# A change to a kernel

A Trainium2 kernel in raw Bass. Each change is traced through the code before it is run; then its result is given, and at the end why.

## The inputs

From the reference program:

~~~python
kernel_name = 'mk_perceiver_d1_seqx_r2_258c3a'
~~~

The reference program's inputs, by name, type and shape:

~~~text
x: float32 [16, 64, 512]
ctx_1024: float32 [16, 1601, 512]
mask_BxSxS2_ik1: int32 [16, 64, 1601]
L0_xattn_gamma: float32 [512]
L0_xattn_beta: float32 [512]
L0_attn_W_qkv: float32 [1536, 512]
L0_attn_W_out: float32 [512, 512]
L0_ffn_router_w: float32 [8, 512]
L0_ffn_expert_w1: float32 [8, 2048, 512]
L0_ffn_expert_w2: float32 [8, 512, 2048]
~~~

## The kernel

This version passes the check below. Parts that the changes do not touch are left out, as marked.

~~~python
from contextlib import ExitStack
import concourse.bass as bass
from concourse import mybir
ALU = mybir.AluOpType
ACT = mybir.ActivationFunctionType
AX = mybir.AxisListType
F32 = mybir.dt.float32
F32R = mybir.dt.float32r
I32 = mybir.dt.int32
P = 128
BATCH, SEQ, D = 16, 64, 512
T = 1601
TILES = BATCH * SEQ // P
KC = D // P
BLK = 512
CHUNKS = -(-T // P)
T_REST = T - (CHUNKS - 1) * P
NBLK = -(-T // BLK)
EXPERTS, FFN = 8, 2048
FB = FFN // BLK
FC = FFN // P
WB, WBLK = 2 * FB, KC * BLK
TOP_K = 2
TOKENS = TILES * P
SLOTS = (TOP_K * TOKENS + EXPERTS * (P - 1)) // P
ROOM = TOKENS // P
PLACES = EXPERTS * ROOM + 1
# ... lines 28 to 35 left out
C_ID, C_TRI, C_ONE, C_ME, C_SPARE, C_EXP = 0, P, 2 * P, 3 * P, 3 * P + 1, 3 * P + 2
C_ROOM = C_EXP + EXPERTS
C_SLOT = C_ROOM + EXPERTS
C_END = C_SLOT + SLOTS * EXPERTS
LOADED_TURNED = 3
# ... lines 41 to 48 stand in the diff
            yield which, 0, n
    for kind in ("xq", "rest0", "rest1", "qr"):
        yield kind, 0, 0
# ... lines 52 to 71 stand in the diff
    i = FILL[kind, t, n]
    return ACTS[i], ACTS[:i + 1].count(ACTS[i])
def bank_at(kind, t, n=0):
    return NBLK + FILL[kind, t, n] % BANKS
def bank_before(kind, t, n=0):
    i = FILL[kind, t, n]
    return copied_at(*FILLS[i - BANKS]) if i >= BANKS else None
def scored_at(j, blk):
    return j * (NBLK - 1) + blk + 1
def summed_at(j, blk):
    return j * NBLK + PV_ORDER.index(blk) + 1
class Steps:
    def __init__(self, engine, semaphore):
        self.engine, self.semaphore, self.before, self.n = engine, semaphore, 0, 0
# ... lines 86 to 91 left out
        self.before, self.n, self.per_turn = turn * per_turn + self.start, 0, per_turn
    def leave(self, turns):
        assert self.n == self.per_turn, self.n
        self.before, self.n = self.start + turns * self.per_turn, 0
def build(nc, x, ctx_in, ctx_turned, mask, gamma, beta, w_qkv, w_out, w_router, w1, w2, consts, acc):
    tokens_x = nc.dram_tensor("tokens_x", (TOKENS + P, D), F32, kind="Internal").ap()
    slots_m = nc.dram_tensor("slots_m", (PLACES * P, ROW), F32, kind="Internal").ap()
    with ExitStack() as stack:
# ... lines 100 to 106 left out
        route = sb("route", [P, 1100])
        zeros = sb("zeros", [P, D])
        row_no = sb("row_no", [P, PLACES], I32)[:]
        with nc.sbuf_tensor("arena", [P, 45704], F32) as arena:
# ... lines 111 to 134 left out
        ones = cst[:, C_ONE:C_ONE + P]
# ... lines 136 to 143 left out
        xn = arena[:, 4096:4608]
        xnT = view(4608, KC, P)
        gT = view(5120, KC, P)
        uu = arena[:, 5632:6144]
        xr = [arena[:, 6144 + i * D:6144 + (i + 1) * D] for i in range(2)]
        xrT = view(7168, KC, P)
# ... lines 150 to 162 left out
        xq = arena[:, 40064:40064 + D]
# ... lines 164 to 172 left out
        w_raw = [w_raw_space[:, b, :] for b in range(WB)]
# ... lines 174 to 183 left out
        at = [0]
        def rt(*dims):
            n = dims[0] * (dims[1] if len(dims) == 2 else 1)
            a = route[:, at[0]:at[0] + n]
            at[0] += n
            return a.rearrange("p (a b) -> p a b", a=dims[0]) if len(dims) == 2 else a
        logit, logit2, tmp, rank = rt(EXPERTS), rt(EXPERTS), rt(EXPERTS), rt(EXPERTS)
        picks = [rt(TOP_K, EXPERTS) for _ in range(2)]
# ... lines 192 to 198 stand in the diff
        meta = [rt(TOP_K, ROW) for _ in range(2)]
        meta_i = [m.bitcast(I32) for m in meta]
        ahead = [rt(ROW) for _ in range(2)]
        gm = [rt(2) for _ in range(2)]
        cnt_i, cnt_r = rt(EXPERTS).bitcast(I32), rt(EXPERTS).bitcast(I32)
        lots, ends = rt(EXPERTS), rt(EXPERTS + 1)
        past, before_f, weighed = rt(SLOTS, EXPERTS), rt(SLOTS), rt(SLOTS, EXPERTS)
# ... lines 206 to 211 stand in the diff
        x_in, x1_in, x_rest_in, cst_in, gb_in = sem("x_in"), sem("x1_in"), sem("x_rest_in"), sem("cst_in"), sem("gb_in")
        wq_in, wk_in, wv_in, wo_in, rw_in = sem("wq_in"), sem("wk_in"), sem("wv_in"), sem("wo_in"), sem("rw_in")
        ctx_here = [sem(f"ctx_here{b}") for b in range(NBLK - 1)]
        ctxT_here = [sem(f"ctxT_here{b}") for b in range(NBLK - 1)]
        rest_here = [sem(f"rest_here{i}") for i in range(RESTS)]
        mask_in = sem("mask_in")
        v_own, p_own = sem("v_own"), sem("p_own")
        xq_ready = sem("xq_ready")
        filled = sem("filled")
        copied = {True: sem("copied_by_act"), False: sem("copied_by_dve")}
# ... lines 222 to 226 left out
        pv_block = sem("pv_block")
# ... lines 228 to 236 left out
        picked, ratio_ready = sem("picked"), sem("ratio_ready")
        pos_ready = sem("pos_ready")
        sent, acc_set = sem("sent"), sem("acc_set")
        count_done, slot_ready = sem("count_done"), sem("slot_ready")
# ... lines 241 to 245 left out
        raw_here = [sem(f"raw_here{b}") for b in range(WB)]
# ... lines 247 to 255 left out
        def load_block(eng, e, b):
            w, n = (w1, b) if b < FB else (w2, b - FB)
            eng.dma_start(w_raw[b], w[bass.ds(e, 1), :, n * WBLK:(n + 1) * WBLK].rearrange("o p n -> p (o n)")
                          ).then_inc(raw_here[b], 16)
        def tile_of(j):
            return res[:, j * D:(j + 1) * D]
        def runs(j):
            return 0 <= j < TILES
# ... lines 264 to 271 left out
        def wait_copied(eng, kind, t, n=0):
            act, count = copied_at(kind, t, n)
            eng.wait_ge(copied[act], count)
        @block.sync
        def _(sp):
            def load_ctx(p, blk):
                if p >= 1:
                    sp.wait_ge(pv_block, summed_at(p - 1, blk))
                for b in range(2):
                    sp.dma_start(ctxb[blk][:, b, :, :],
                                 ctx_in[2 * p + b, blk * BLK:(blk + 1) * BLK, :].rearrange("(c p) d -> p c d", p=P)
                                 ).then_inc(ctx_here[blk], 16)
            def load_rest(p):
                if p >= RESTS:
                    sp.wait_ge(pv_block, summed_at(p - RESTS, NBLK - 1))
                for b in range(2):
                    sp.dma_start(rest[p % RESTS][0:T_REST, b, :], ctx_in[2 * p + b, (CHUNKS - 1) * P:T, :]
                                 ).then_inc(rest_here[p % RESTS], 16)
            def load_turned(p, blk):
                if p >= 1:
                    sp.wait_ge(scored, scored_at(p - 1, blk))
                for b in range(2):
                    sp.dma_start(ctxT[blk][:, b, :, :], ctx_turned[2 * p + b, :, LOADED_TURNED - 1 - blk, :, :]
                                 ).then_inc(ctxT_here[blk], 16)
            def load_mask(p):
                if p >= 1:
                    sp.wait_ge(bound_ready, p)
                sp.dma_start(mask_sb, mask[p * P:(p + 1) * P, :]).then_inc(mask_in, 16)
            def store_sum(t):
                act, count = copied_at("out", t)
                sp.wait_ge(copied[act], count)
                sp.dma_start(acc[t * P:(t + 1) * P, :], tile_of(t)).then_inc(acc_set, 16)
            def store_token(t):
                sp.wait_ge(xn2_ready, t + 1)
                sp.dma_start(tokens_x[t * P:(t + 1) * P, :], xr[t % 2]).then_inc(x_out[t % 2], 16)
            sp.dma_start(res[:, 0:D], x[0:P, :]).then_inc(x_in, 16)
            sp.dma_start(raw_q, w_qkv[:, 0:WBLK].rearrange("p (k h) -> p k h", k=KC)).then_inc(wq_in, 16)
            sp.dma_start(raw_k, w_qkv[:, WBLK:2 * WBLK].rearrange("p (k h) -> p k h", k=KC)).then_inc(wk_in, 16)
            load_rest(0)
            load_mask(0)
            for blk in range(NBLK - 1):
                load_turned(0, blk)
            load_ctx(0, 0)
            load_rest(1)
            sp.wait_ge(filled, filled_at("wk", 0, KC - 1))
            sp.dma_start(raw_v, w_qkv[:, 2 * WBLK:].rearrange("p (k h) -> p k h", k=KC)).then_inc(wv_in, 16)
            sp.dma_start(raw_out, w_out.rearrange("p (k h) -> p k h", k=KC)).then_inc(wo_in, 16)
            load_mask(1)
            load_turned(1, 0)
            sp.wait_ge(zero_set, 2)
            sp.dma_start(slots_m.rearrange("(p s) d -> p s d", p=P), nobody).then_inc(zero_out, 16)
            sp.dma_start(tokens_x[TOKENS:TOKENS + P, :], zeros[:]).then_inc(zero_out, 16)
            sp.dma_start(acc[TOKENS:TOKENS + P, :], zeros[:]).then_inc(acc_set, 16)
            load_turned(1, 1)
            load_turned(1, 2)
            sp.dma_start(res[:, 2 * D:].rearrange("p (t d) -> p t d", d=D),
                         x[2 * P:, :].rearrange("(t p) d -> p t d", p=P)).then_inc(x_rest_in, 16)
            load_rest(2)
            load_mask(2)
# ... lines 331 to 357 stand in the diff
        @block.gpsimd
        def _(pool):
            own = Steps(pool, p_own)
            def bounds(p):
                pool.wait_ge(mask_in, p * 16 + 16)
                if p >= 1:
                    wait_copied(pool, "qr", p - 1)
                carry_pool_waits(pool, own)
                pool.tensor_scalar(bound, mask_sb, 0, MASKED - LIMIT, ALU.is_equal, ALU.mult).then_inc(bound_ready, 1)
            def add_bias(j):
                pool.wait_ge(xq_ready, j + 1)
                carry_pool_waits(pool, own)
                pool.tensor_tensor(tile_of(j), tile_of(j), bet, ALU.add).then_inc(biased, 1)
            def places_kept(t):
                pool.wait_ge(sent, t * (16 * TOP_K))
                if t < TILES:
                    pool.tensor_tensor(small[:, 40 + t:41 + t], small[:, 21:22], small[:, 21:22], ALU.add
                                       ).then_inc(places_free, 1)
            def send(t):
                par = t % 2
                if t >= 1:
                    places_kept(t)
                pool.wait_ge(pos_ready, t + 1)
                carry_pool_waits(pool, own)
                for n in range(TOP_K):
                    where = bass.IndirectOffsetOnAxis(ap=pos[par][:, n:n + 1], axis=0)
                    pool.indirect_dma_start(out=slots_m, out_offset=where, in_=meta[par][:, n, :], in_offset=None
                                            ).then_inc(sent, 16)
            pool.iota(row_no, pattern=[[1, PLACES]], base=0, channel_multiplier=PLACES).then_inc(row_counted, 1)
            own.then_next(pool.memset(small[:, 21:22], 0.0))
            for n in range(2):
                pool.memset(small[:, 24 + n:25 + n], 0.0).then_inc(places_free, 1)
            bounds(0)
            pool.wait_ge(gb_in, 32)
# ... lines 392 to 404 stand in the diff
                row = 0 if isinstance(i, int) and i == 0 else pool.value_load(
                    slot_at[0:1, bass.ds(i, 1)], min_val=0, max_val=(PLACES - 1) * P)
                if not (isinstance(i, int) and i < 2):
                    pool.wait_ge(gate_ready, i - 1)
# ... lines 409 to 420 left out
            def add(i, h, par):
# ... lines 422 to 424 left out
                pool.indirect_dma_start(
                    out=acc, out_offset=bass.IndirectOffsetOnAxis(ap=gm[par].bitcast(I32)[:, 1:2], axis=0),
                    in_=yb[par], in_offset=None, compute_op=ALU.add).then_inc(added[par], 16)
                pool.wait_ge(added[par], h * 16 + 16)
            def slot(i, h, par):
# ... lines 430 to 433 left out
                with pool.If(in_use(pool) > i):
                    add(i, h, par)
                    if not static or i + 2 < SLOTS:
                        keep(par)
            for par in range(2):
                pool.wait_ge(x_out[par], 16 * (TILES // 2))
# ... lines 440 to 444 left out
            pool.wait_ge(acc_set, 16 * (TILES + 1))
# ... lines 446 to 457 left out
        def _(pe):
            att_ps = bank(NBLK - 1)
            def open_fill(kind, t, n=0):
                if (prev := bank_before(kind, t, n)) is not None:
                    act, count = prev
                    pe.wait_ge(copied[act], count)
                return bank(bank_at(kind, t, n))
            def turn_weights(kind, raw, hc):
# ... lines 466 to 468 left out
                mm.then_inc(filled, 1)
            def fold(kind, left, right):
                for m in range(KC):
# ... lines 472 to 475 left out
                    mm.then_inc(filled, 1)
            def turn_rows(kind, t, rows):
# ... lines 478 to 480 left out
                mm.then_inc(filled, 1)
# ... lines 482 to 484 left out
            def turn_rest(p):
                pe.wait_ge(rest_here[p % RESTS], p // RESTS * 32 + 32)
                for b in range(2):
# ... lines 488 to 491 left out
                    mm.then_inc(filled, 1)
            def scores(p, blk):
                if blk == 0:
                    wait_copied(pe, "xq", p)
                pe.wait_ge(ctxT_here[blk], p * 32 + 32)
                if p >= 1:
                    pe.wait_ge(masked, p * 2 if blk >= 2 else p * 2 - 1)
                for k in range(KC):
                    for b in range(2):
                        mm = pe.matmul(bank(blk)[64 * b:64 * b + 64, :], xqT[:, k, 64 * b:64 * b + 64],
                                       ctxT[blk][:, b, k, :], start=(k == 0), stop=(k == KC - 1))
                mm.then_inc(scored, 1)
            def rest_scores(p):
                wait_copied(pe, "rest1", p)
                o = open_fill("qr", p)
                for k in range(KC):
                    for b in range(2):
                        mm = pe.matmul(o[64 * b:64 * b + 64, 0:T_REST], xqT[:, k, 64 * b:64 * b + 64],
                                       ctxT_rest[:, b, k, :], start=(k == 0), stop=(k == KC - 1))
                mm.then_inc(filled, 1)
            def turn_prob(j):
                pe.wait_ge(exp_done, j + 1)
                for n, blk in enumerate(PV_ORDER):
                    o = open_fill("p", j, n)
                    for c in range(4 * blk, min(4 * blk + 4, CHUNKS)):
                        m = P if c < CHUNKS - 1 else T_REST
                        mm = pe.transpose(o[0:m, (c % 4) * P:(c % 4 + 1) * P], prob[:, c * P:c * P + m], ident)
                    mm.then_inc(filled, 1)
            def sums(j, blk):
# ... lines 521 to 524 left out
                if blk < NBLK - 1:
                    pe.wait_ge(ctx_here[blk], j * 32 + 32)
# ... lines 527 to 536 left out
                mm.then_inc(pv_block, 1)
            def turn_first(t):
                pe.wait_ge(xn_ready, t + 1)
                turn_rows("xn", t, xn)
            def keys(t):
                wait_copied(pe, "xn", t)
                o = open_fill("g", t)
                for hc in range(KC):
                    for k in range(KC):
                        mm = pe.matmul(o[:, hc * P:(hc + 1) * P], scores_w[:, k, hc * P:(hc + 1) * P], xnT[:, k, :],
                                       start=(k == 0), stop=(k == KC - 1))
                mm.then_inc(filled, 1)
            def own_scores(t):
                wait_copied(pe, "g", t)
                o = open_fill("s", t)
                for k in range(KC):
                    mm = pe.matmul(o[:, 0:P], gT[:, k, :], xnT[:, k, :], start=(k == 0), stop=(k == KC - 1))
                mm.then_inc(filled, 1)
            def values(t):
                wait_copied(pe, "xn", t)
                o = open_fill("u", t)
                for k in range(KC):
                    mm = pe.matmul(o, xnT[:, k, :], values_w[:, k, :], start=(k == 0), stop=(k == KC - 1))
                mm.then_inc(filled, 1)
            def turn_own_probs(t):
                wait_copied(pe, "s", t)
                o = open_fill("pt", t)
                pe.transpose(o[:, 0:P], pr, ident).then_inc(filled, 1)
            def weigh(t):
                wait_copied(pe, "pt", t)
                wait_copied(pe, "u", t)
                o = open_fill("out", t)
                pe.matmul(o, prT, uu, start=True, stop=True).then_inc(filled, 1)
            def turn_second(t):
                pe.wait_ge(xn2_ready, t + 1)
                turn_rows("xr", t, xr[t % 2])
            def router(t):
                wait_copied(pe, "xr", t)
                if t == 0:
                    pe.wait_ge(rw_in, 16)
                o = open_fill("logit", t)
                for k in range(KC):
                    mm = pe.matmul(o[:, 0:EXPERTS], xrT[:, k, :], rw_sb[:, k, :], start=(k == 0), stop=(k == KC - 1))
                mm.then_inc(filled, 1)
            def ranks(t):
                par = t % 2
# ... lines 583 to 589 stand in the diff
                turn_weights("wq", raw_q, hc)
            pe.wait_ge(wk_in, 16)
            for hc in range(KC):
                turn_weights("wk", raw_k, hc)
            for n in range(KC - 2, KC):
# ... lines 595 to 598 left out
            for blk in range(NBLK - 1):
                scores(0, blk)
            rest_scores(0)
            pe.wait_ge(wv_in, 16)
            for hc in range(KC):
                turn_weights("wv", raw_v, hc)
            pe.wait_ge(wo_in, 16)
            wait_copied(pe, "wv", 0, KC - 1)
# ... lines 607 to 655 stand in the diff
                pe.matmul(out, rows[0], low, start=False, stop=False)
                return pe.matmul(out, rows[1], high, start=False, stop=stop)
            UB, HB, YB, XB = [bank(0), bank(1), bank(2)], [bank(3), bank(4)], [bank(5), bank(6)], bank(7)
            def turn_x(i, h, par):
                pe.wait_ge(x_here[par], h * 16 + 16)
# ... lines 661 to 665 left out
            def up(i, e, par, f):
                pe.wait_ge(w_ready, e * WB + (f + 1))
# ... lines 668 to 680 left out
            def down(i, e, par, f):
                pe.wait_ge(h_ready, i * FB + (f + 1))
                pe.wait_ge(w_ready, e * WB + (FB + f + 1))
# ... lines 684 to 720 left out
        def _(act):
            def copy_fill(kind, t, dst, n=0, shown=None):
                act.wait_ge(filled, filled_at(kind, t, n))
                o = bank(bank_at(kind, t, n))
                act.copy(dst, shown(o) if shown else o).then_inc(copied[True], 1)
            def by_chunk(o):
                return o.rearrange("p (k t) -> p k t", k=KC)
            def copy_query(p):
                act.wait_ge(filled, filled_at("xq", p))
                act.mul(xqT, by_chunk(bank(bank_at("xq", p))), SCALE).then_inc(copied[True], 1)
# ... lines 731 to 733 left out
            def copy_probs(j):
                for n, blk in enumerate(PV_ORDER):
                    if blk < NBLK - 1:
                        copy_fill("p", j, probT[:, 4 * blk:4 * blk + 4, :], n, lambda o: o.rearrange("p (c q) -> p c q", c=4))
                    else:
                        copy_fill("p", j, probT[0:T_REST, CHUNKS - 1, :], n, lambda o: o[0:T_REST, 0:P])
            def exps(j):
                act.wait_ge(negtop_ready, j + 1)
                nc.scalar.activation(prob, prob, ACT.Exp, bias=negtop[:, j % 2:j % 2 + 1], scale=1.0,
                                     accum_out=rowsum[:, j % 2:j % 2 + 1]).then_inc(exp_done, 1)
            def own_exps(t):
                act.wait_ge(top_ready, t + 1)
                if t == 0:
                    act.wait_ge(pr_clear, 1)
                else:
                    act.wait_ge(filled, filled_at("pt", t - 1))
                o = bank(bank_at("s", t))
                for b in range(2):
                    q = slice(64 * b, 64 * b + 64)
                    e = nc.scalar.activation(pr[q, 64 * b:64 * b + 64], o[q, 64 * b:64 * b + 64], ACT.Exp,
                                             bias=own_negtop[q, :], scale=SCALE, accum_out=own_sum[q, :])
                e.then_inc(copied[True], 1)
            def gate_exp(t):
                act.wait_ge(picked, t + 1)
                nc.scalar.activation(ratio[t % 2], ratio[t % 2], ACT.Exp).then_inc(ratio_ready, 1)
            def split_high(e, b):
                act.wait_ge(raw_here[b], e * 16 + 16)
                act.copy(w_high[b], w_raw[b]).then_inc(w_high_ready, 1)
# ... lines 762 to 767 left out
            for kind, dst in (("wq", turned_q), ("wk", turned_k), ("m", scores_w)):
                for n in range(0, KC, 2):
                    copy_fill(kind, 0, dst[:, n, :], n)
            copy_query(0)
            copy_rest(0)
            for n in range(KC):
                copy_fill("wv", 0, turned_v[:, n, :], n)
            exps(0)
            for n in range(KC):
# ... lines 777 to 804 stand in the diff
                act.wait_ge(up_done, i * FB + (f + 1))
                if not (isinstance(i, int) and i == 0):
                    act.wait_ge(h_turned, i * FB + (f - FB + 1))
                nc.scalar.activation(hid[:, f * BLK:(f + 1) * BLK], bank(f % 3), ACT.Gelu).then_inc(gelu_done, 1)
            def high_h(i, f):
# ... lines 810 to 812 left out
                act.copy(h_parts[:, 0, 4 * f:4 * f + 4, :], bank(3 + f % 2).rearrange("p (c t) -> p c t", c=4)
                         ).then_inc(h_high_ready, 1)
            def high_x(i, par):
                act.wait_ge(x_turned, i + 1)
                act.copy(xT_parts[par][0], bank(7).rearrange("p (k t) -> p k t", k=KC)).then_inc(x_high_ready, 1)
            def slot(i, par, last=False):
# ... lines 819 to 822 left out
                def if_first(b):
                    if first is None:
                        split_high(e, b)
                    else:
                        with act.If(first):
                            split_high(e, b)
# ... lines 829 to 831 left out
                if not last:
                    with act.If(after > e):
                        load_block(act, after, 0)
                        load_block(act, after, 1)
# ... lines 836 to 860 left out
            act.wait_ge(res1, TILES)
            act.wait_ge(pv_block, NBLK * TILES)
# ... lines 863 to 877 left out
        def _(dve):
# ... lines 879 to 899 left out
            def copy_fill(kind, n, dst):
                dve.wait_ge(filled, filled_at(kind, 0, n))
                dve.tensor_copy(dst, bank(bank_at(kind, 0, n))).then_inc(copied[False], 1)
            def queries(p):
                dve.wait_ge((x_in, x1_in, x_rest_in)[min(p, 2)], 16)
                if p >= 1:
                    dve.wait_ge(filled, filled_at("xq", p - 1))
                normalize(xq, tile_of(p)).then_inc(xq_ready, 1)
            def softmax(j):
                dve.wait_ge(bound_ready, j + 1)
                if j >= 1:
                    dve.wait_ge(filled, filled_at("p", j - 1, NBLK - 1))
                for a, b, blk in ((0, 2 * BLK, 1), (2 * BLK, 3 * BLK, 2)):
                    dve.wait_ge(scored, scored_at(j, blk))
                    dve.scalar_tensor_tensor(out=prob[:, a:b], in0=bound[:, a:b], scalar=LIMIT, in1=ps[:, a:b],
                                             op0=ALU.add, op1=ALU.min).then_inc(masked, 1)
                dve.wait_ge(filled, filled_at("qr", j))
                dve.scalar_tensor_tensor(out=prob[:, 3 * BLK:T], in0=bound[:, 3 * BLK:T], scalar=LIMIT,
                                         in1=bank(bank_at("qr", j))[:, 0:T_REST], op0=ALU.add, op1=ALU.min
                                         ).then_inc(copied[False], 1)
                dve.wait_ge(masked, j * 2 + 2)
                wait_copied(dve, "qr", j)
                own.then_next(dve.tensor_reduce(top, prob, AX.X, ALU.max))
                dve.tensor_scalar(negtop[:, j % 2:j % 2 + 1], top, -1.0, None, ALU.mult).then_inc(negtop_ready, 1)
            def attended(j):
                dve.wait_ge(pv_block, j * NBLK + NBLK)
# ... lines 926 to 936 left out
                dve.scalar_tensor_tensor(out=tile_of(j), in0=att, scalar=rstd, in1=tile_of(j),
                                         op0=ALU.mult, op1=ALU.add).then_inc(res1, 1)
            def first_norm(t):
                dve.wait_ge(res1, t + 1)
                if t == 0:
                    dve.wait_ge(zero_out, 32)
                if t >= 1:
                    dve.wait_ge(filled, filled_at("xn", t - 1))
                normalize(xn, tile_of(t)).then_inc(xn_ready, 1)
            def tops(t):
                dve.wait_ge(filled, filled_at("s", t))
                o = bank(bank_at("s", t))
                for b in range(2):
                    q = slice(64 * b, 64 * b + 64)
                    own.then_next(dve.tensor_reduce(own_top[q, :], o[q, 64 * b:64 * b + 64], AX.X, ALU.max))
                dve.tensor_scalar(own_negtop, own_top, -SCALE, None, ALU.mult).then_inc(top_ready, 1)
            def copy_pt(t):
                wait_copied(dve, "s", t)
                own.then_next(dve.reciprocal(own_inv, own_sum))
                dve.wait_ge(filled, filled_at("pt", t))
                dve.tensor_copy(prT, bank(bank_at("pt", t))[:, 0:P]).then_inc(copied[False], 1)
            def second_norm(t):
                dve.wait_ge(filled, filled_at("out", t))
                dve.scalar_tensor_tensor(out=tile_of(t), in0=bank(bank_at("out", t)), scalar=own_inv,
                                         in1=tile_of(t), op0=ALU.mult, op1=ALU.add).then_inc(copied[False], 1)
                wait_copied(dve, "out", t)
                if t >= 2:
                    dve.wait_ge(filled, filled_at("xr", t - 2))
                    dve.wait_ge(x_out[t % 2], t // 2 * 16)
                normalize(xr[t % 2], tile_of(t)).then_inc(xn2_ready, 1)
            def route_first(t):
                par = t % 2
                dve.wait_ge(filled, filled_at("logit", t))
                dve.tensor_copy(logit, bank(bank_at("logit", t))[:, 0:EXPERTS]).then_inc(copied[False], 1)
                wait_copied(dve, "logit", t)
                src = logit
                for n in range(TOP_K):
# ... lines 974 to 977 left out
                    own.then_next(dve.tensor_scalar(pick[par][n], tmp, low, None, ALU.is_equal))
                    if n == 0:
                        own.then_next(dve.scalar_tensor_tensor(out=logit2, in0=pick[par][0], scalar=-HUGE, in1=logit,
                                                               op0=ALU.mult, op1=ALU.add))
# ... lines 982 to 988 stand in the diff
                dve.wait_ge(filled, filled_at("rank", t))
                dve.tensor_tensor(rank, bank(bank_at("rank", t))[:, 0:EXPERTS], room_at, ALU.add).then_inc(copied[False], 1)
                wait_copied(dve, "rank", t)
                own.then_next(dve.tensor_tensor(ranked, picks[par],
                                                rank.unsqueeze(1).to_broadcast([P, TOP_K, EXPERTS]), ALU.mult))
                own.then_next(dve.tensor_reduce(posf, ranked, AX.X, ALU.add))
# ... lines 995 to 997 left out
                own.then_next(dve.tensor_scalar(low, ratio[par], 1.0, None, ALU.add))
                own.then_next(dve.reciprocal(meta[par][:, 0, 0:1], low))
                own.then_next(dve.tensor_tensor(meta[par][:, 1, 0:1], ratio[par], meta[par][:, 0, 0:1], ALU.mult))
                dve.tensor_scalar(token, token, float(P), None, ALU.add).then_inc(pos_ready, 1)
                dve.wait_ge(pos_ready, t + 1)
            def split_low(e, b):
                dve.wait_ge(w_high_ready, e * WB + (b + 1))
                dve.tensor_tensor(w_low[:, b, :], w_raw[b], w_high[b].bitcast(F32), ALU.subtract).then_inc(w_ready, 1)
            def low_x(i, par):
                dve.wait_ge(x_high_ready, i + 1)
                dve.tensor_tensor(xT_parts[par][1], bank(7).rearrange("p (k t) -> p k t", k=KC),
# ... lines 1009 to 1016 left out
            dve.tensor_scalar(nobody[:, :, 1].bitcast(I32), row_no, float(TOKENS), None, ALU.add
                              ).then_inc(zero_set, 1)
            dve.memset(pr, 0.0).then_inc(pr_clear, 1)
            own.then_next(dve.memset(cum[0], 0.0))
            dve.wait_ge(cst_in, 16)
            own.then_next(dve.tensor_copy(token, me))
            for kind, dst in (("wq", turned_q), ("wk", turned_k), ("m", scores_w)):
                for n in range(1, KC, 2):
# ... lines 1025 to 1050 stand in the diff
            dve.wait_ge(count_done, 1)
            own.then_next(dve.tensor_scalar(cnt_i, bank(6)[:, 0:EXPERTS], float(P - 1), None, ALU.add))
            own.then_next(dve.tensor_scalar(cnt_r, cnt_i, 7, None, ALU.logical_shift_right))
            own.then_next(dve.tensor_scalar(lots, cnt_r, 1.0, None, ALU.max))
            own.then_next(dve.memset(ends[:, 0:1], 0.0))
            for e in range(EXPERTS):
                own.then_next(dve.tensor_tensor(ends[:, e + 1:e + 2], ends[:, e:e + 1], lots[:, e:e + 1], ALU.add))
            own.then_next(dve.tensor_copy(used, ends[:, EXPERTS:EXPERTS + 1]))
            wide = [P, SLOTS, EXPERTS]
            own.then_next(dve.tensor_tensor(past, slot_no, ends[:, 1:].unsqueeze(1).to_broadcast(wide), ALU.is_ge))
            own.then_next(dve.tensor_reduce(before_f, past, AX.X, ALU.add))
            own.then_next(dve.tensor_tensor(weighed, past, lots.unsqueeze(1).to_broadcast(wide), ALU.mult))
            own.then_next(dve.tensor_reduce(taken, weighed, AX.X, ALU.add))
            own.then_next(dve.tensor_scalar(slot_e, before_f, float(EXPERTS - 1), None, ALU.min))
            own.then_next(dve.scalar_tensor_tensor(out=slot_f, in0=before_f, scalar=float(ROOM), in1=slot_no[:, :, 0],
                                                   op0=ALU.mult, op1=ALU.add))
            own.then_next(dve.tensor_tensor(slot_f, slot_f, taken, ALU.subtract))
            dve.tensor_scalar(slot_at, slot_f, float(PLACES - 1), float(P), ALU.min, ALU.mult).then_inc(slot_ready, 1)
            def low_h(i, f):
                dve.wait_ge(h_high_ready, i * FB + (f + 1))
                chunks = slice(4 * f, 4 * f + 4)
                dve.tensor_tensor(h_parts[:, 1, chunks, :], bank(3 + f % 2).rearrange("p (c t) -> p c t", c=4),
                                  h_parts[:, 0, chunks, :].bitcast(F32), ALU.subtract).then_inc(h_ready, 1)
            def copy_y(i, h, par):
# ... lines 1075 to 1078 left out
                dve.tensor_scalar(yb[par], bank(5 + par), gm[par][:, 0:1], None, ALU.mult).then_inc(y_ready, 1)
            def expert(i):
                return dve.value_load(slot_e[0:1, bass.ds(i, 1)], min_val=0, max_val=EXPERTS - 1)
# ... lines 1082 to 1159 left out
~~~

## The check

Each version is built for the chip and then run in the instruction-level simulator with its race detector on. The run must end, and the outputs must be finite and agree with the reference within bounds. A version can fail by a data race, a semaphore race, a deadlock, NaN or inf, wrong values, a read of memory that it has not written, or a refusal by the build. The simulator fills memory that was never written with NaN and refuses most reads of bytes that still belong to an earlier tile. The race detector takes semaphore waits and drains, with what follows from them, as order. Queue order serves between TensorE's matmuls and transposes, except in the row-tile case below; on another engine it does not order a compute instruction's write after an earlier compute instruction's read, whatever the distance. It also counts as data races, when nothing orders them, two engines on one PSUM bank and 32-partition quadrant, reads included; two matmuls from different row tiles of one tiling mode into one bank and quadrant; and two Pool instructions in which different Q7 cores both read or both write the same 16 partitions, the cores being counted from each operand's start partition. A wait on an engine's compute instruction covers its earlier compute instructions. Most reads of SBUF or PSUM bytes last written under another tensor's name are refused, padding included.

## Change 1, to the kernel above

~~~diff
--- before.py
+++ after.py
@@ -41,8 +41,7 @@
 PV_ORDER = [NBLK - 1] + list(range(NBLK - 1))
 BANKS = 4
 RESTS = 3
-ROUNDS = TILES + 3
-FIRST = {"xq": 1, "rest0": 1, "rest1": 1, "qr": 1}
+LAST = TILES - 1
 def fill_order():
     for which in ("wq", "wk", "m"):
         for n in range(KC):
@@ -52,20 +51,30 @@
     for which in ("wv", "vo"):
         for n in range(KC):
             yield which, 0, n
-    for r in range(ROUNDS):
-        if 0 <= r - 1 < TILES:
-            for n in range(NBLK):
-                yield "p", r - 1, n
-        for kind, t in (("out", r - 3), ("qr", r), ("xr", r - 3), ("xn", r - 2), ("logit", r - 3), ("g", r - 2),
-                        ("s", r - 2), ("rank", r - 3), ("u", r - 2), ("xq", r + 1), ("rest0", r + 1), ("rest1", r + 1),
-                        ("pt", r - 2)):
-            if 0 <= t < TILES and FIRST.get(kind, 0) <= t:
+    for kind in ("xq", "rest0", "rest1"):
+        yield kind, 1, 0
+    for r in range(1, TILES):
+        for n in range(NBLK):
+            yield "p", r - 1, n
+        for kind, t in (("logit", r - 3), ("xn", r - 2), ("qr", r), ("rank", r - 3), ("g", r - 2), ("s", r - 2),
+                        ("u", r - 2), ("pt", r - 2), ("out", r - 2), ("xq", r + 1), ("rest0", r + 1),
+                        ("rest1", r + 1), ("xr", r - 2)):
+            if 0 <= t < TILES:
                 yield kind, t, 0
+    for n in range(NBLK):
+        yield "p", LAST, n
+    for kind, t in (("logit", LAST - 2), ("xn", LAST - 1), ("rank", LAST - 2), ("g", LAST - 1), ("u", LAST - 1),
+                    ("s", LAST - 1), ("xn", LAST), ("g", LAST), ("pt", LAST - 1), ("s", LAST), ("out", LAST - 1),
+                    ("u", LAST), ("pt", LAST), ("xr", LAST - 1), ("out", LAST), ("logit", LAST - 1), ("xr", LAST),
+                    ("logit", LAST), ("rank", LAST - 1), ("rank", LAST)):
+        yield kind, t, 0
 FILLS = list(fill_order())
 FILL = {key: i for i, key in enumerate(FILLS)}
-def by_act(kind, n):
+def by_act(kind, t, n):
+    if kind == "xn":
+        return t != LAST
     return n % 2 == 0 if kind in ("wq", "wk", "m") else kind not in ("out", "qr", "logit", "rank", "pt")
-ACTS = [by_act(kind, n) for kind, t, n in FILLS]
+ACTS = [by_act(kind, t, n) for kind, t, n in FILLS]
 def filled_at(kind, t, n=0):
     return FILL[kind, t, n] + 1
 def copied_at(kind, t, n=0):
@@ -192,7 +201,7 @@
         pick = [[both_picks[:, n, :] for n in range(TOP_K)] for both_picks in picks]
         ranked = rt(TOP_K, EXPERTS)
         both = [rt(EXPERTS) for _ in range(2)]
-        cum = [rt(EXPERTS) for _ in range(2)]
+        cum = [rt(EXPERTS) for _ in range(TILES + 1)]
         best, low, posf, token = rt(TOP_K), rt(1), rt(TOP_K), rt(1)
         ratio = [rt(1) for _ in range(2)]
         pos = [rt(TOP_K).bitcast(I32) for _ in range(2)]
@@ -206,6 +215,7 @@
         taken, slot_f = rt(SLOTS), rt(SLOTS)
         used = rt(1).bitcast(I32)
         slot_e, slot_at = rt(SLOTS).bitcast(I32), rt(SLOTS).bitcast(I32)
+        assert at[0] <= 1100
         ps = stack.enter_context(nc.psum_tensor("ps", [P, 8 * BLK], F32))
         def bank(i, n=1):
             return ps[:, i * BLK:(i + n) * BLK]
@@ -331,27 +341,26 @@
             sp.wait_ge(filled, filled_at("vo", 0, KC - 1))
             load_ctx(0, 1)
             load_ctx(0, 2)
-            for r in range(1, ROUNDS):
+            for r in range(1, TILES):
                 if runs(r + 1):
-                    load_turned(r + 1, 0)
-                    load_turned(r + 1, 1)
-                if runs(r - 3):
-                    store_sum(r - 3)
-                if runs(r + 1):
-                    load_turned(r + 1, 2)
-                if runs(r - 3):
-                    store_token(r - 3)
-                if runs(r):
-                    load_ctx(r, 0)
-                    if runs(r + 2):
-                        load_mask(r + 2)
-                        load_rest(r + 2)
-                    load_ctx(r, 1)
-                    load_ctx(r, 2)
-                if r == TILES:
-                    for b in range(WB):
-                        sp.wait_ge(pv_block, summed_at(TILES - 1, min(b // 2, NBLK - 2)))
-                        load_block(sp, 0, b)
+                    for blk in range(NBLK - 1):
+                        load_turned(r + 1, blk)
+                load_ctx(r, 0)
+                if runs(r + 2):
+                    load_mask(r + 2)
+                    load_rest(r + 2)
+                load_ctx(r, 1)
+                if runs(r - 2):
+                    store_sum(r - 2)
+                load_ctx(r, 2)
+                if runs(r - 2):
+                    store_token(r - 2)
+            for b in range(WB):
+                sp.wait_ge(pv_block, summed_at(LAST, min(b // 2, NBLK - 2)))
+                load_block(sp, 0, b)
+            for t in (LAST - 1, LAST):
+                store_sum(t)
+                store_token(t)
             sp.wait_ge(acc_set, 16 * (TILES + 1))
             for par in range(2):
                 sp.wait_ge(x_out[par], 16 * (TILES // 2))
@@ -392,13 +401,14 @@
             add_bias(0)
             bounds(1)
             pool.wait_ge(zero_out, 32)
-            for r in range(1, ROUNDS):
-                if runs(r):
-                    add_bias(r)
+            for r in range(1, TILES):
+                add_bias(r)
                 if runs(r + 1):
                     bounds(r + 1)
                 if runs(r - 3):
                     send(r - 3)
+            for t in range(LAST - 2, TILES):
+                send(t)
             places_kept(TILES)
             rows = Steps(pool, row_steps)
             def fetch(i, h, par):
@@ -583,7 +593,7 @@
                 pe.wait_ge(picked, t + 1)
                 o = open_fill("rank", t)[:, 0:EXPERTS]
                 pe.matmul(o, before_me, both[par], start=True, stop=False)
-                pe.matmul(o, ones, cum[par], start=False, stop=True).then_inc(filled, 1)
+                pe.matmul(o, ones, cum[t], start=False, stop=True).then_inc(filled, 1)
             pe.wait_ge(cst_in, 16)
             pe.wait_ge(wq_in, 16)
             for hc in range(KC):
@@ -607,49 +617,67 @@
             fold("vo", turned_v, raw_out)
             turn_query(1)
             turn_rest(1)
-            for r in range(1, ROUNDS):
-                if runs(r - 1):
-                    turn_prob(r - 1)
-                if runs(r):
-                    scores(r, 0)
+            for r in range(1, TILES):
+                turn_prob(r - 1)
                 if runs(r - 3):
-                    weigh(r - 3)
-                if runs(r):
-                    for blk in range(1, NBLK - 1):
-                        scores(r, blk)
-                    rest_scores(r)
-                if runs(r - 3):
-                    turn_second(r - 3)
+                    router(r - 3)
+                scores(r, 0)
+                scores(r, 1)
                 if runs(r - 2):
                     turn_first(r - 2)
-                if runs(r - 1):
-                    sums(r - 1, PV_ORDER[0])
-                    sums(r - 1, PV_ORDER[1])
-                if runs(r - 3):
-                    router(r - 3)
-                if runs(r - 1):
-                    sums(r - 1, PV_ORDER[2])
-                    sums(r - 1, PV_ORDER[3])
-                if runs(r - 2):
-                    if r == 2:
-                        for n in range(KC - 2, KC):
-                            wait_copied(pe, "m", 0, n)
-                    keys(r - 2)
-                    own_scores(r - 2)
+                scores(r, 2)
+                rest_scores(r)
                 if runs(r - 3):
                     ranks(r - 3)
+                if r == 2:
+                    for n in range(KC - 2, KC):
+                        wait_copied(pe, "m", 0, n)
+                    wait_copied(pe, "vo", 0, KC - 1)
                 if runs(r - 2):
-                    if r == 2:
-                        wait_copied(pe, "vo", 0, KC - 1)
+                    keys(r - 2)
+                sums(r - 1, PV_ORDER[0])
+                sums(r - 1, PV_ORDER[1])
+                if runs(r - 2):
+                    own_scores(r - 2)
                     values(r - 2)
+                    turn_own_probs(r - 2)
+                sums(r - 1, PV_ORDER[2])
+                if runs(r - 2):
+                    weigh(r - 2)
+                sums(r - 1, PV_ORDER[3])
                 if runs(r + 1):
                     turn_query(r + 1)
                     turn_rest(r + 1)
                 if runs(r - 2):
-                    turn_own_probs(r - 2)
-            for kind in ("rank", "pt", "u", "xr"):
-                wait_copied(pe, kind, TILES - 1)
-            pe.matmul(bank(6)[:, 0:EXPERTS], ones, cum[TILES % 2], start=True, stop=True).then_inc(count_done, 1)
+                    turn_second(r - 2)
+            turn_prob(LAST)
+            router(LAST - 2)
+            sums(LAST, PV_ORDER[0])
+            sums(LAST, PV_ORDER[1])
+            turn_first(LAST - 1)
+            sums(LAST, PV_ORDER[2])
+            ranks(LAST - 2)
+            sums(LAST, PV_ORDER[3])
+            keys(LAST - 1)
+            values(LAST - 1)
+            own_scores(LAST - 1)
+            turn_first(LAST)
+            keys(LAST)
+            turn_own_probs(LAST - 1)
+            own_scores(LAST)
+            weigh(LAST - 1)
+            values(LAST)
+            turn_own_probs(LAST)
+            turn_second(LAST - 1)
+            weigh(LAST)
+            router(LAST - 1)
+            turn_second(LAST)
+            router(LAST)
+            ranks(LAST - 1)
+            ranks(LAST)
+            for kind, t, n in FILLS[-BANKS:]:
+                wait_copied(pe, kind, t, n)
+            pe.matmul(bank(6)[:, 0:EXPERTS], ones, cum[TILES], start=True, stop=True).then_inc(count_done, 1)
             def product(out, rows, high, low, k, start, stop):
                 high, low = high[:, k * BLK:(k + 1) * BLK], low[:, k * BLK:(k + 1) * BLK]
                 pe.matmul(out, rows[0], high, start=start, stop=False)
@@ -777,28 +805,37 @@
                 copy_fill("vo", 0, values_w[:, n, :], n)
             copy_query(1)
             copy_rest(1)
-            for r in range(1, ROUNDS):
-                if runs(r - 1):
-                    copy_probs(r - 1)
-                if runs(r - 3):
-                    copy_fill("xr", r - 3, xrT, shown=by_chunk)
-                if r == TILES + 1:
-                    for b in range(2):
-                        split_high(0, b)
+            for r in range(1, TILES):
+                copy_probs(r - 1)
                 if runs(r - 2):
                     copy_fill("xn", r - 2, xnT, shown=by_chunk)
-                if runs(r):
-                    exps(r)
+                if runs(r - 3):
+                    gate_exp(r - 3)
+                exps(r)
                 if runs(r - 2):
                     copy_fill("g", r - 2, gT, shown=by_chunk)
-                if runs(r - 3):
-                    gate_exp(r - 3)
-                if runs(r - 2):
                     own_exps(r - 2)
                     copy_fill("u", r - 2, uu)
                 if runs(r + 1):
                     copy_query(r + 1)
                     copy_rest(r + 1)
+                if runs(r - 2):
+                    copy_fill("xr", r - 2, xrT, shown=by_chunk)
+            copy_probs(LAST)
+            copy_fill("xn", LAST - 1, xnT, shown=by_chunk)
+            gate_exp(LAST - 2)
+            copy_fill("g", LAST - 1, gT, shown=by_chunk)
+            copy_fill("u", LAST - 1, uu)
+            own_exps(LAST - 1)
+            copy_fill("g", LAST, gT, shown=by_chunk)
+            own_exps(LAST)
+            copy_fill("u", LAST, uu)
+            for b in range(2):
+                split_high(0, b)
+            copy_fill("xr", LAST - 1, xrT, shown=by_chunk)
+            copy_fill("xr", LAST, xrT, shown=by_chunk)
+            gate_exp(LAST - 1)
+            gate_exp(LAST)
             def expert(i):
                 return act.value_load(slot_e[0:1, bass.ds(i, 1)], min_val=0, max_val=EXPERTS - 1)
             def gelu(i, f):
@@ -982,7 +1019,7 @@
                         src = logit2
                 own.then_next(dve.tensor_tensor(ratio[par], best[:, 1:2], best[:, 0:1], ALU.subtract))
                 own.then_next(dve.tensor_tensor(both[par], pick[par][0], pick[par][1], ALU.add))
-                dve.tensor_tensor(cum[1 - par], cum[par], both[par], ALU.add).then_inc(picked, 1)
+                dve.tensor_tensor(cum[t + 1], cum[t], both[par], ALU.add).then_inc(picked, 1)
             def route_second(t):
                 par = t % 2
                 dve.wait_ge(places_free, t + 1)
@@ -1025,26 +1062,37 @@
                     copy_fill(kind, n, dst[:, n, :])
             softmax(0)
             queries(1)
-            for r in range(1, ROUNDS):
-                if runs(r - 2):
-                    attended(r - 2)
-                    first_norm(r - 2)
-                if runs(r - 3):
-                    second_norm(r - 3)
-                if runs(r):
-                    softmax(r)
+            for r in range(1, TILES):
                 if runs(r - 3):
                     route_first(r - 3)
+                softmax(r)
+                if runs(r - 3):
+                    route_second(r - 3)
                 if runs(r + 1):
                     queries(r + 1)
-                if r == TILES + 1:
-                    split_low(0, 0)
                 if runs(r - 2):
                     tops(r - 2)
-                if runs(r - 3):
-                    route_second(r - 3)
-                if runs(r - 2):
                     copy_pt(r - 2)
+                    second_norm(r - 2)
+                attended(r - 1)
+                first_norm(r - 1)
+            route_first(LAST - 2)
+            route_second(LAST - 2)
+            attended(LAST)
+            first_norm(LAST)
+            tops(LAST - 1)
+            dve.wait_ge(filled, filled_at("xn", LAST))
+            dve.tensor_copy(xnT, bank(bank_at("xn", LAST)).rearrange("p (k t) -> p k t", k=KC)).then_inc(copied[False], 1)
+            copy_pt(LAST - 1)
+            tops(LAST)
+            second_norm(LAST - 1)
+            copy_pt(LAST)
+            second_norm(LAST)
+            route_first(LAST - 1)
+            route_first(LAST)
+            route_second(LAST - 1)
+            route_second(LAST)
+            split_low(0, 0)
             for b in range(1, 3):
                 split_low(0, b)
             low_x(0, 0)
~~~

### Trace

1. Hunks in order.
- Fill list: `ROUNDS`/`FIRST` go, `LAST = 7` comes. Rounds 1..7 plus a tail set the PSUM bank of each fill (4 + index % 4) and the `filled`/`copied` counts.
- `by_act` takes t, and "xn" 7 moves to `copied[False]`.
- `cum` grows from 2 to 9 buffers, with an assert on `route`.
- SP: the stores for r-2 move between and after the `load_ctx` calls; expert blocks, then stores 6 and 7, follow the loop.
- Pool: sends 5..7 follow the loop.
- PE: `cum[t]`, new round, new tail, final wait on `FILLS[-BANKS:]`.
- ACT and DVE: new rounds and tails; DVE copies xn 7 into `xnT`.

2. Does the PE issue fills in list order? A middle round, r=4, issues p3 (four), logit1, xn2, qr4, rank1, g2, s2, u2, pt2, out2, xq5, rest0, rest1, xr2. The list says the same. Tail on PE: p7, logit5, xn6, rank5, g6, u6, s6, xn7, g7, pt6, s7, out6, u7, pt7, xr6, out7, logit6, xr7, logit7, rank6, rank7. The tuple agrees item by item. At r=1 the list has p0, qr1, xq2, rest0/1 2, and the PE does the same. The `filled` counts hold.

3. Do the copy counters match their engines?
- ACT in a round: p, xn, g, s, u, xq, rests, xr, as listed. ACT tail: p7, xn6, g6, u6, s6, g7, s7, u7, xr6, xr7, the filtered list.
- DVE in a round: logit, qr, rank, pt, out. DVE tail: logit5, rank5, xn7, pt6, out6, pt7, out7, logit6, logit7, rank6, rank7.

Both match, and `wait_copied(pe, "xn", 7)` resolves to the DVE semaphore, which the new `tensor_copy` increments.

4. Can a steady round block itself? At round r `turn_prob(r-1)` needs `exps(r-1)` and copies of xq r, rests and xr r-3, all from round r-1. `turn_first(r-2)` needs `first_norm(r-2)`, now at the end of DVE round r-1, behind `sums(r-2)` of PE round r-1. `ranks(r-3)` needs `route_first(r-3)`, first on DVE. `keys` reuses the bank of logit r-3, already copied. pt reuses rank r-3's bank, so `route_second(r-3)` must run. It needs `places_free` r-2: for r=5 that is 3, given by `send(1)` in Pool round 4. xr reuses out's bank. No cycle.

5. Tail reuse, each four back: u6 after logit5, s6 after xn6, xn7 after rank5, g7 after g6, pt6 after u6, s7 after s6, out6 after xn7, u7 after g7, pt7 after pt6, xr6 after s7, out7 after out6, logit6 after u7, xr7 after pt7, logit7 after xr6, rank6 after out7, rank7 after logit6. `out7` needs `second_norm(6)`, which DVE runs before `copy_pt(7)` and which needs only out6 and x_out[0] at 48, tokens 0, 2, 4. ACT's xr6 copy stands behind `split_high(0, b)`, needing SP blocks 0 and 1; SP reaches them after token 5 and waits only on `pv_block`. `route_second(6)` needs `places_free` 7 from `places_kept(5)`, ahead of `send(5)`'s pos wait; `route_second(7)` needs 8, after send 5. `gate_exp(6)` follows xr7, which needs `second_norm(7)`, ahead of `route_first(6)`. No cycle.

6. Is `xnT` overwritten by DVE while the PE reads tile 6? The DVE waits `filled_at("xn", 7)`. The PE issued `keys(6)`, `values(6)` and `own_scores(6)` before that fill, and the wait covers them. ACT's tile-6 write is before `keys(6)` through its copy wait. The DVE reads PSUM, which the Trainium skill's PSUM page allows, and the shape [P, 4, 128] matches.

7. Other single buffers.
- `gT`: g7 follows s6.
- `uu`: u7 follows out6. `prT`: pt7 follows out6.
- `pr`: `own_exps(7)` waits filled pt6.
- `own_sum`: ACT rewrites it after top_ready 8, which follows `copy_pt(6)`'s reciprocal.
- `own_negtop`: `tops(7)` follows the copied s6 wait.
- `own_inv`: `copy_pt(7)` follows `second_norm(6)`, whose reader is awaited by `wait_copied`.
- `xrT`: xr6 follows router 5 and xr7 follows router 6. Each closes by a filled wait.

8. `probT` is rewritten after p(j) fills, behind `sums(j-1)` in both loop and tail. `xqT` is rewritten after xq r+1, behind `rest_scores(r)`. `xr[t % 2]` keeps both its waits.

9. Is routing state safe with `route_first(6)`, `route_first(7)`, then seconds? Parity 0 was last read by `route_second(4)`, `ranks(4)` and `gate_exp(4)`, finished in round 7; parity 1 by tile 5's in the early tail. `cum[7]`, written with `picked` only, is read by `route_first(7)`'s last instruction after its own step waits, which cover earlier DVE work. `cum[0]` has the memset and `cum[t + 1]` is written before each reader; final `cum[8]` follows `ranks(7)`'s wait on picked 8.

10. `route` grows by 56 columns. SLOTS is 23, so with a small ROW the total is near 713 columns. ROW's value is left out, so the exact total is not formed.

11. Same-engine scratch: `second_norm(r-2)` now stands directly before `attended(r-1)`, and at r=1 `queries(2)` before `attended(0)`. The last `normalize` instruction increments `xn2_ready` or `xq_ready`, not the own counter. If `attended` began by rewriting a scalar which that instruction reads, nothing printed would order it. Lines 926 to 936 and `normalize` are left out. A first step followed by an own wait would cover the earlier read for all later steps. The verdict cannot rest on this. `second_norm(7)` before `route_first(6)` closes by the logit copy wait.

12. Final PSUM handover: `FILLS[-4:]` is xr7, logit7, rank6, rank7, one per bank 4..7, and earlier users of each bank were awaited by `open_fill`. The count matmul in bank 6 is free of readers. In the attention work the PE writes the att bank only in sums, whose hidden guard meets `attended(r-2)` one round earlier than before.

13. SP: `load_block` waits the same `pv_block` values, and the splits come no earlier than before relative to attention work. Pool biases still precede `attended(r-1)`: `add_bias(r-1)` runs in round r-1.

14. Orders, counts and buffer reuse agree in the loop and the tail. The riskiest new access is the DVE write of `xnT` for tile 7, closed by `dve.wait_ge(filled, filled_at("xn", LAST))`. What remains is the unseen start of `attended`, where a race is possible. The forecast is a pass.

Verdict before the run: it passes the check (chance of passing: 80 in 100).

### Result

The version passed the check. It also gave the right result on a Trainium2 chip.

## Why change 1 passed

A near version failed with a data race:

~~~text
RaceCondition: Single-core race (core 0)
WRITE(route) without proper synchronization with prior op READ(route) which is PE instruction #1062, but this WRITE is only synchronized with PE instructions through #1060.
Prior Instruction I-2365 :  PE Matmult out=[dt.float32@ps_set+3072:[[4096, 128], [1, 8]]] in=[dt.float32@route_set+96:[[1100, 128], [1, 8]], dt.float32@cst_set+256:[[586, 128], [1, 128]]] start_tensor_calc=False stop_tensor_calc=True tile_size=(128, 128) tile_position=(0, 0)  update:S[filled]++1
[cut]
~~~

From that version to this one:

~~~diff
--- before.py
+++ after.py
@@ -202,5 +202,5 @@
         ranked = rt(TOP_K, EXPERTS)
         both = [rt(EXPERTS) for _ in range(2)]
-        cum = [rt(EXPERTS) for _ in range(2)]
+        cum = [rt(EXPERTS) for _ in range(TILES + 1)]
         best, low, posf, token = rt(TOP_K), rt(1), rt(TOP_K), rt(1)
         ratio = [rt(1) for _ in range(2)]
@@ -216,4 +216,5 @@
         used = rt(1).bitcast(I32)
         slot_e, slot_at = rt(SLOTS).bitcast(I32), rt(SLOTS).bitcast(I32)
+        assert at[0] <= 1100
         ps = stack.enter_context(nc.psum_tensor("ps", [P, 8 * BLK], F32))
         def bank(i, n=1):
@@ -593,5 +594,5 @@
                 o = open_fill("rank", t)[:, 0:EXPERTS]
                 pe.matmul(o, before_me, both[par], start=True, stop=False)
-                pe.matmul(o, ones, cum[par], start=False, stop=True).then_inc(filled, 1)
+                pe.matmul(o, ones, cum[t], start=False, stop=True).then_inc(filled, 1)
             pe.wait_ge(cst_in, 16)
             pe.wait_ge(wq_in, 16)
@@ -677,5 +678,5 @@
             for kind, t, n in FILLS[-BANKS:]:
                 wait_copied(pe, kind, t, n)
-            pe.matmul(bank(6)[:, 0:EXPERTS], ones, cum[TILES % 2], start=True, stop=True).then_inc(count_done, 1)
+            pe.matmul(bank(6)[:, 0:EXPERTS], ones, cum[TILES], start=True, stop=True).then_inc(count_done, 1)
             def product(out, rows, high, low, k, start, stop):
                 high, low = high[:, k * BLK:(k + 1) * BLK], low[:, k * BLK:(k + 1) * BLK]
@@ -1019,5 +1020,5 @@
                 own.then_next(dve.tensor_tensor(ratio[par], best[:, 1:2], best[:, 0:1], ALU.subtract))
                 own.then_next(dve.tensor_tensor(both[par], pick[par][0], pick[par][1], ALU.add))
-                dve.tensor_tensor(cum[1 - par], cum[par], both[par], ALU.add).then_inc(picked, 1)
+                dve.tensor_tensor(cum[t + 1], cum[t], both[par], ALU.add).then_inc(picked, 1)
             def route_second(t):
                 par = t % 2
~~~

The easiest place to break is the running expert count in the tail. There the DVE runs `route_first(LAST)` before `route_second(LAST - 1)`, so nothing has waited for `ranks(6)`.

With two buffers, `route_first(7)` wrote `cum[1 - par]`, which is `cum[0]`, while `ranks(6)` reads `cum[0]`. The DVE had waited only for the fill of logit 7, and the PE issues `router(LAST)` before `ranks(LAST - 1)`.

The near run fits this. Offset 96 in `route` is `cum[0]` (32 + 32 + 16 + 16 columns before it). Offset 3072 in `ps` is bank 6, where rank 6 falls (fill 154 of 0 to 155). PE #1062 is then the second matmul of `ranks(6)`, and #1060 the last of `router(7)`. The part of the message shown does not name the write, but the only printed write of `cum[0]` after the fill of logit 7 is the `cum` add of `route_first(7)`, and the repair changes only the `cum` buffers and adds an assert.

Now `cum[t + 1]` has its own buffer for every tile, so tile 7 writes `cum[8]` while `ranks(6)` reads `cum[6]`. No write reuses a buffer that a matmul has read. In the loop, `route_second(t)` waits for the rank fill before `route_first(t + 1)`, so two buffers would do there.

The deciding rule comes from the check and the message: a write must be synchronized with the earlier PE read.

The trace in hindsight. The forecast was right. Step 9 is nearest to deciding it, but it argues mainly that `cum` is written before it is read. It never tests the write of `route_first(7)` against the read of `ranks(6)`, the one hazard the nine buffers remove, and step 14 names `xnT` as the riskiest access instead. Steps 2 to 7 carry the order, counter, bank and single-buffer arguments. Steps 10, 11 and 12 touch left-out lines: ROW, `normalize` with the start of `attended`, and the guard in `sums`. The pass settles those doubts for the check; the chip gave the right result too.

To carry over. When a tail runs two producers of a ping-pong running sum before the wait that covered its reader, check each write against the matmul still reading that buffer, and see whether the other engine's awaited fill comes before or after that read.
